# A change to a kernel

A Trainium2 kernel in raw Bass. Each change is traced through the code before it is run; then its result is given, and at the end why.

## The inputs

The reference program's inputs, by name, type and shape:

~~~text
x: float32 [8, 128, 256]
fside_S2_0: float32 [128]
ctx_2048: float32 [8, 128, 256]
mask_SxS2_bc0: bool [128, 128]
mask_BxS2_bk0: bool [8, 128]
L0_attn_Wq: float32 [256, 256]
L0_attn_Wk: float32 [256, 256]
L0_attn_Wv: float32 [256, 256]
L0_attn_Wo: float32 [256, 256]
L0_attn_bo: float32 [256]
L0_xattn_k: float32 [16, 256]
L0_ffn_shared_w1: float32 [2, 256, 176]
L0_ffn_shared_b1: float32 [2, 176]
L0_ffn_shared_w2: float32 [2, 176, 256]
L0_ffn_shared_b2: float32 [2, 256]
L0_ffn_routed_w1: float32 [16, 256, 176]
L0_ffn_routed_b1: float32 [16, 176]
L0_ffn_routed_w2: float32 [16, 176, 256]
L0_ffn_routed_b2: float32 [16, 256]
L0_ffn_centroids: float32 [16, 256]
L0_ffn_bias: float32 [16]
L1_attn_Wq: float32 [256, 256]
L1_attn_bq: float32 [256]
L1_attn_Wk: float32 [256, 256]
L1_attn_bk: float32 [256]
L1_attn_Wv: float32 [256, 256]
L1_attn_bv: float32 [256]
L1_attn_Wo: float32 [256, 256]
L1_attn_bo: float32 [256]
L1_xattn_Wq: float32 [256, 256]
L1_xattn_bq: float32 [256]
L1_xattn_Wk: float32 [64, 256]
L1_xattn_bk: float32 [64]
L1_xattn_Wv: float32 [64, 256]
L1_xattn_bv: float32 [64]
L1_xattn_Wo: float32 [256, 256]
L1_xattn_bo: float32 [256]
L1_ffn_router_w: float32 [32, 256]
L1_ffn_e_bias: float32 [32]
L1_ffn_W_gate: float32 [32, 256, 128]
L1_ffn_W_up: float32 [32, 256, 128]
L1_ffn_W_down: float32 [32, 128, 256]
L1_ffn_shared_gate: float32 [256, 256]
L1_ffn_shared_up: float32 [256, 256]
L1_ffn_shared_down: float32 [256, 256]
~~~

## The kernel

This version passes the check below. Parts that the changes do not touch are left out, as marked.

~~~python
from contextlib import ExitStack
import concourse.bass as bass
from concourse import mybir
from concourse.alu_op_type import AluOpType as ALU
ACT = mybir.ActivationFunctionType
AX = mybir.AxisListType
F32 = mybir.dt.float32
BF16 = mybir.dt.bfloat16
F16 = mybir.dt.float16
U8 = mybir.dt.uint8
U16 = mybir.dt.uint16
P = 128
B = 8
D = 256
DC = D // P
# ... lines 16 to 19 left out
HF = 512
NH = T // HF
CH, CI = 16, 8
NS, NR, FF, KR = 2, 16, 176, 4
# ... lines 24 to 27 left out
GROUP = 32
# ... lines 29 to 31 left out
SC = SLOTS // P
SCALE1 = 2.5
# ... lines 34 to 39 stand in the diff
        def sb(name, shape, dt=F32):
            return ctx.enter_context(nc.sbuf_tensor(name, shape, dt))
        sems = {}
        def S(name):
            if name not in sems:
                sems[name] = ctx.enter_context(nc.semaphore(name))
            return sems[name]
        X = sb("X", [P, B, D])
        xn = sb("xn", [P, B, D])
# ... lines 49 to 51 left out
        wr0 = sb("wr0", [P, 2048])
        WTs = [sb(f"WT{i}", [P, 4, DC, D]) for i in range(2)]
        ident = sb("ident", [P, P])
        identb = sb("identb", [P, P], BF16)
        identh = sb("identh", [P, P], F16)
        causal = sb("causal", [P, P], BF16)
        chgroup = sb("chgroup", [P, P])
        before = sb("before", [P, P], BF16)
        onesb = sb("onesb", [P, P], BF16)
        slot_iota = sb("slot_iota", [P, CAP])
        bbc = sb("bbc", [P, 5, D])
# ... lines 63 to 70 left out
        stats = sb("stats", [P, B, 6])
        mv = sb("mv", [P, B, 2])
# ... lines 73 to 80 stand in the diff
        W2 = R1[:, DC * F0:DC * F0 + NB0 * D].rearrange("p (k d) -> p k d", k=NB0)
# ... lines 82 to 103 stand in the diff
        ub = R2[:, 6144:8192].rearrange("p (b d) -> p b d", b=B)
        wb = R2[:, 12288:14336].rearrange("p (b d) -> p b d", b=B)
# ... lines 106 to 140 left out
        gp1 = wr0[:, 1704:1704 + B * 13].rearrange("p (b e) -> p b e", b=B)
        m81 = wr0[:, 1808:1872].rearrange("p (b e) -> p b e", b=B)
# ... lines 143 to 151 stand in the diff
        big1 = pb1[:, 0:128].rearrange("p (g a) -> p g a", a=2)
        small1 = pb1[:, 128:256].rearrange("p (g a) -> p g a", a=2)
        t1 = pb1[:, 256:320]
        t2 = pb1[:, 320:448].rearrange("p (g a) -> p g a", a=2)
# ... lines 156 to 168 left out
        EW16 = [two_experts(t_) for t_ in (
# ... lines 170 to 174 left out
            PT[:, :, :].rearrange("p a k -> p (a k)"))]
        PS = ctx.enter_context(nc.psum_tensor("PS", [P, 8, 512], F32))
# ... lines 177 to 194 stand in the diff
        def job_list(c):
            one = [(0, 0), (0, 1), (1, 0)] + ([] if c is CROSS else [(1, 1)])
# ... lines 197 to 206 stand in the diff
        GE = 4
        NGR = E1 // GE
# ... lines 209 to 211 left out
        def _(sp):
            tot = {}
            def load(dst, src, sem, **kw):
                tot[sem] = tot.get(sem, 0) + 16
                sp.dma_start(dst, src, **kw).then_inc(S(sem), 16)
# ... lines 217 to 223 left out
            def stack(c):
                scr = qk_scr[ATTENTIONS.index(c)]
                dv = c["dv"]
                tiles = 4 if c is CROSS else 2
                pitch = P // tiles
                for half in range(NH):
                    ts = slice(half * HF, (half + 1) * HF)
                    sp.wait_ge(S(f"att_parked{half}"), past(c, "parked") + 64)
                    for tile in range(tiles):
                        for w, parts in ((0, (0, 0, 1)), (1, (2, 3, 2))):
                            for term, part in enumerate(parts):
                                row = pitch * tile + dv * term
                                if w == 1 and c is CROSS:
                                    src = scr[part, 0:64, ts].rearrange("(g d) t -> d g t", g=8)
                                else:
                                    src = scr[part, :, ts].rearrange("(g s d) t -> s d g t", g=8, s=tiles)[tile]
                                dst = (QS, c["KS"])[w]
                                sp.dma_start(dst[row:row + dv, :, ts], src).then_inc(S(f"att_stacked{half}"), 16)
            stack(SELF0)
            sp.wait_ge(S("att_s"), 2 * B)
# ... lines 244 to 251 stand in the diff
            sp.wait_ge(S("att_proj"), 2 * B)
            load(WTs[1][:, :, :, :], A["wt_s1"], "w_s1")
            for e in range(E1):
                if e == WRING:
                    stack(CROSS)
                if e >= WRING and e % GE == 0:
                    sp.wait_ge(S("cwA_lo"), (e - WRING) // GE + 1)
# ... lines 259 to 266 left out
        def _(pool):
            chain = [0]
            def link(ins):
                chain[0] += 1
                ins.then_inc(S("pool_chain"), 1)
                pool.wait_ge(S("pool_chain"), chain[0])
            g = nc.gpsimd
            link(g.memset(mhalf[:, :], -0.5))
# ... lines 275 to 282 stand in the diff
                        rstd_of(stage, b)
                    if b >= 1 and then:
# ... lines 285 to 292 left out
            g.affine_select(out=ident[:, :], in_=ident[:, :], compare_op=ALU.not_equal, fill=1.0, base=0,
                            pattern=[[-1, P]], channel_multiplier=1).then_inc(S("const"), 1)
            def add_row(c, stage, b):
# ... lines 296 to 326 stand in the diff
            g.tensor_copy(identh[:, :], ident[:, :]).then_inc(S("const"), 1)
            band(chgroup, chgroup[:, :].rearrange("p (a i) -> p a i", a=CH), 0, CI - 1,
                 [[-CI, CH], [0, CI]]).then_inc(S("const"), 1)
            link(g.memset(onesb[:, :], 1.0))
            g.affine_select(out=before[:, :], in_=onesb[:, :], compare_op=ALU.is_ge, fill=0.0, base=-1,
# ... lines 332 to 338 stand in the diff
                if h >= 2:
# ... lines 340 to 354 left out
            for half in range(NH):
                pool.wait_ge(S("xn16_hi"), half + 1)
                ts = slice(half * HF, (half + 1) * HF)
                pool.wait_ge(S("x_flat"), B)
                g.tensor_tensor(xn16[:, 1, :, ts], xnT[:, :, ts], xn16[:, 0, :, ts], ALU.subtract).then_inc(S("xn16_lo"), 1)
            for i in range(NH * NB0):
# ... lines 361 to 363 left out
                g.tensor_tensor(w1s[:, i % 4, 1, :, 0:m], W1[:, :, blk * P:blk * P + m], w1s[:, i % 4, 0, :, 0:m],
                                ALU.subtract).then_inc(S("w16_lo"), 1)
                g.tensor_tensor(w2s[0:m, i % 4, 1, :], W2[0:m, blk, :], w2s[0:m, i % 4, 0, :],
                                ALU.subtract).then_inc(S("w16_lo"), 1)
                if i == NB0 + 2:
# ... lines 369 to 376 stand in the diff
                pool.wait_ge(S("xs_hi"), b + 1)
                g.tensor_tensor(xs[1][:, b, :], xn[:, b, :], xs[0][:, b, :], ALU.subtract).then_inc(S("xs_lo"), 1)
            for j in range(NH * DC):
                half, ic = divmod(j, DC)
                pool.wait_ge(S("s_up"), j + 1)
                g.tensor_tensor(hs[:, ic, half * HF:(half + 1) * HF], gact[:, j % 2, :], uact[:, j % 2, :],
                                ALU.mult).then_inc(S("hs"), 1)
# ... lines 384 to 389 left out
        def _(act):
            s = nc.scalar
            chain = [0]
            def link(ins):
                chain[0] += 1
                ins.then_inc(S("act_chain"), 1)
                act.wait_ge(S("act_chain"), chain[0])
# ... lines 397 to 402 left out
            def park(c, half):
                scr = qk_scr[ATTENTIONS.index(c)]
                ts = slice(half * HF, (half + 1) * HF)
# ... lines 406 to 413 left out
            def attention(c, stage):
                n, H, dv, upb = c["n"], c["H"], c["dv"], c["upb"]
                cross = n == "ax"
                xnt(stage)
                act.wait_ge(S("small"), 16)
                for i, (half, w, cc) in enumerate(job_list(c)):
                    m = 64 if cross and w else P
                    act.wait_ge(S("att_qk_ps"), past(c, "qk_ps") + i + 1)
                    s.activation(pair[0:m, 2 * w, cc, half * HF:(half + 1) * HF], bank(i % 4, parts=m), ACT.Identity,
                                 bias=bcol[0:m, c["qb"], 2 * w + cc:2 * w + cc + 1]).then_inc(S("att_qk_hi"), 1)
# ... lines 424 to 455 stand in the diff
            act.dma_start(bbc[:, :, :], A["rows"]).then_inc(S("rows"), 16)
            attention(SELF0, 0)
            xnt(1)
            xnt(2)
            for half in range(NH):
                act.wait_ge(S("xnT_ready"), 2 * B + (half + 1) * B // NH)
                ts = slice(half * HF, (half + 1) * HF)
# ... lines 463 to 531 left out
            for k in range(SC):
                act.wait_ge(S("Y_ps"), k + 1)
                s.activation(Y2[:, 0, k, :], bank(4 + k % 4, D), ACT.Copy,
                             scale=wslot[:, k:k + 1]).then_inc(S("y_hi"), 1)
        @block.vector
        def _(dve):
            v = nc.vector
            chain = [0]
            def link(ins):
# ... lines 541 to 559 stand in the diff
                if stage < 5:
                    dve.wait_ge(S("x_updated"), stage * B + b + 1)
                    variance(b)
# ... lines 563 to 583 stand in the diff
                for i, (half, w, cc) in enumerate(job_list(c)):
                    m = 64 if cross and w else P
                    ts = slice(half * HF, (half + 1) * HF)
                    dve.wait_ge(S("att_qk_hi"), past(c, "qk_hi") + i + 1)
# ... lines 588 to 635 stand in the diff
            for b in range(B):
                v.scalar_tensor_tensor(ub[:, b, :], xn[:, b, :], skip[:, 0:1], CT[:, b, :], ALU.mult,
                                       ALU.mult).then_inc(S("ub"), 1)
            for b in range(B):
                dve.wait_ge(S("skip_ps"), b + 1)
                v.tensor_tensor(wb[:, b, :], CT[:, b, :], bank(4 + b % 2, 256), ALU.mult).then_inc(S("wb_ready"), 1)
            for h in range(CH):
                for m in range(DC):
# ... lines 644 to 647 left out
                    v.tensor_tensor(z, bank(i % 4).rearrange("p (b i j) -> p b i j", b=B, i=CI),
                                    x1.unsqueeze(3).broadcast_to([P, B, CI, CI]), ALU.mult).then_inc(S("z"), 1)
                    dve.wait_ge(S("z"), i + 1)
                    v.tensor_reduce(oT[:, m, :].rearrange("p (b c) -> p b c", b=B)[:, :, h * CI:(h + 1) * CI],
                                    z.rearrange("p b i j -> p b j i"), AX.X, ALU.add).then_inc(S("oT"), 1)
# ... lines 653 to 661 stand in the diff
            link(v.tensor_tensor(sc0[:, :, 0:NR], rs0, bias0[:, :].unsqueeze(1).broadcast_to([P, B, NR]), ALU.add))
# ... lines 663 to 678 left out
            for part in range(3):
                lo = part * GROUP + NS
# ... lines 681 to 685 left out
            for i in range(NH * NB0):
# ... lines 687 to 695 left out
                v.tensor_tensor(hg16[0:m, i % 3, 1, :], hg[0:m, i % 2, :], hg16[0:m, i % 3, 0, :],
                                ALU.subtract).then_inc(S("hg16"), 1)
                if i % NB0 == NB0 - 1:
                    half = i // NB0
                    dve.wait_ge(S("down0"), i + 1)
# ... lines 701 to 709 stand in the diff
            link(v.memset(mk1[:, :, E1:36], NEG))
# ... lines 711 to 811 left out
        def _(pe):
            PRODUCTS = ((0, 0), (0, 1), (1, 0))
            def mm(o_, l, r, start, stop):
                return nc.tensor.matmul(o_, l, r, start=start, stop=stop)
            def tr(o_, i_):
                k = i_.shape[0]
                return nc.tensor.transpose(o_, i_, ident[0:k, 0:k])
            def xnt(stage):
                for b in range(B):
# ... lines 821 to 824 left out
                    for cc in range(DC):
                        ins = tr(PS[:, TURN[stage] + b % 2, cc * P:(cc + 1) * P], xn[:, b, cc * P:(cc + 1) * P])
                    ins.then_inc(S("xnT_ps"), 1)
# ... lines 828 to 834 stand in the diff
                src = ctxT if cross else xnT
                pe.wait_ge(S("xnT_ready"), stage * B + B)
                for i, (half, w, cc) in enumerate(job_list(c)):
                    m = 64 if cross and w else P
                    if i >= 4:
                        pe.wait_ge(S("att_qk"), past(c, "qk") + i - 3)
                    for dc in range(DC):
                        ins = mm(bank(i % 4, parts=m), WT[:, w, dc, cc * P:cc * P + m],
                                 (src if w else xnT)[:, dc, half * HF:(half + 1) * HF], dc == 0, dc == 1)
# ... lines 844 to 932 stand in the diff
                    pe.wait_ge(S("wb_ready"), b - 1)
                mm(bank(4 + b % 2, 256), chgroup[:, :], ub[:, b, :], True, True).then_inc(S("skip_ps"), 1)
# ... lines 935 to 969 left out
            def up(i):
                half, blk = divmod(i, NB0)
                m = P if blk < NB0 - 1 else LAST0
                ts = slice(half * HF, (half + 1) * HF)
# ... lines 974 to 1014 left out
            WT = WTs[1]
            pe.wait_ge(S("w_s1"), 16)
            for j in range(NH * DC):
                half, ic = divmod(j, DC)
                ts = slice(half * HF, (half + 1) * HF)
                if j >= 2:
                    pe.wait_ge(S("s_up"), j - 1)
                for w in range(2):
                    for dc in range(DC):
# ... lines 1024 to 1030 stand in the diff
                    mm(o_, onesb[:, :], selb1[:, b2, :], b2 == 0, False)
                ins = mm(o_, before[:, :], selb1[:, b, :], b == 0, True)
# ... lines 1033 to 1050 left out
            def turn_onehots(k):
# ... lines 1052 to 1055 left out
                o_ = PS[:, 6 + k % 2, :].bitcast(F16)
# ... lines 1057 to 1104 left out
            for b in range(B):
                if b >= 4:
                    pe.wait_ge(S("x_updated"), 5 * B + b - 3)
                o_ = bank(b % 4, D)
# ... lines 1109 to 1116 left out
def lay_out(a):
    import numpy as np
    def wt(*ws):
# ... lines 1120 to 1140 left out
    rows = np.zeros((P, 5, D), np.float32)
# ... lines 1142 to 1152 left out
    gate, up = (a[f"L1_ffn_W_{n}"].reshape(E1, DC, P, I1).transpose(2, 0, 1, 3).reshape(P, E1, DC * I1)
                for n in ("gate", "up"))
# ... lines 1155 to 1165 stand in the diff
        small=small, rows=rows, toe=toe, sel=sel.reshape(3 * GROUP, F0),
        w1=w1.transpose(1, 0, 2).reshape(DC, P, F0).transpose(1, 0, 2),
# ... lines 1168 to 1185 left out
~~~

## The check

Each version is built for the chip and then run in the instruction-level simulator with its race detector on. The run must end, and the outputs must be finite and agree with the reference within bounds. A version can fail by a data race, a semaphore race, a deadlock, NaN or inf, wrong values, a read of memory that it has not written, or a refusal by the build. The simulator fills memory that was never written with NaN and refuses most reads of bytes that still belong to an earlier tile.

## Change 1, to the kernel above

~~~diff
--- before.py
+++ after.py
@@ -34,6 +34,7 @@
 ESPAN = [(0, 11), (11, 22), (22, 32)]
 WRING = 16
 NSMALL = 157 + NB0
+NMASK = B * P + P
 def decoder_kernel(nc, A, out):
     ctx = ExitStack()
     with ctx:
@@ -73,8 +74,10 @@
         rstd = sb("rstd", [P, B])
         veps = sb("veps", [P, B])
         mhalf = sb("mhalf", [P, 1])
-        mx = sb("mx", [P, 2, 8])
-        rec = sb("rec", [P, 2, 32])
+        mx = sb("mx", [P, 4, 8], BF16)
+        rec = sb("rec", [P, 2, 8])
+        nT = sb("nT", [P, 2, 2 * P])
+        negidb = sb("negidb", [P, P], BF16)
         b2cat = sb("b2cat", [NE0, D])
         R1 = sb("R1", [P, DC * F0 + NB0 * D])
         W1 = R1[:, 0:DC * F0].rearrange("p (c f) -> p c f", c=DC)
@@ -82,22 +85,20 @@
         EW = R1[:, 0:WRING * 3 * D].rearrange("p (e w) -> p e w", e=WRING)
         R2 = sb("R2", [P, 16384])
         pair = R2[:, 0:4096].bitcast(F16).rearrange("p (s c t) -> p s c t", s=4, c=DC)
-        Ph = R2[:, 0:2048].bitcast(F16).rearrange("p (n h k) -> p n h k", n=4, h=8)
-        Pl = R2[:, 2048:4096].bitcast(F16).rearrange("p (n h k) -> p n h k", n=4, h=8)
+        PTm = R2[:, 0:4096].rearrange("p (n h q) -> p n h q", n=4, h=8)
         QS = R2[:, 4096:8192].bitcast(F16).rearrange("p (g t) -> p g t", g=8)
         KSa = R1[:, 4096:8192].bitcast(F16).rearrange("p (g t) -> p g t", g=8)
         KSb = R2[:, 8192:12288].bitcast(F16).rearrange("p (g t) -> p g t", g=8)
-        VH = R2[:, 12288:13376].bitcast(F16)
-        VL = R2[:, 13376:14464].bitcast(F16)
-        V16 = [v_.rearrange("p (b h e) -> p b h e", b=B, h=16) for v_ in (VH, VL)]
-        V8 = [v_[:, 0:B * 72].rearrange("p (b h e) -> p b h e", b=B, h=8) for v_ in (VH, VL)]
+        VC = R2[:, 12288:12288 + B * 272].rearrange("p (b w) -> p b w", b=B)
         Toe = R2[:, 8192:12288].rearrange("p (h l) -> p h l", h=CH)
         xmask = R2[:, 14464:14464 + B * P // 2].bitcast(BF16).rearrange("p (b k) -> p b k", b=B)
         att = R2[:, 14976:14976 + 2 * D].rearrange("p (n d) -> p n d", n=2)
-        vf = att
         attT = R2[:, 15488:15488 + D].rearrange("p (c t) -> p c t", c=DC)
-        mk8 = R2[:, 15744:16000].bitcast(U8).rearrange("p (b k) -> p b k", b=B)
-        mq8 = R2[:, 16000:16032].bitcast(U8)
+        m8 = R2[:, 15744:15744 + NMASK // 4].bitcast(U8)
+        mk8 = m8[:, 0:B * P].rearrange("p (b k) -> p b k", b=B)
+        mq8 = m8[:, B * P:B * P + P]
+        LMs = R2[:, 12288:13312].bitcast(BF16).rearrange("p (n h k) -> p n h k", n=2, h=8)
+        LMx = wr0[:, 0:1024].bitcast(BF16).rearrange("p (n h k) -> p n h k", n=2, h=8)
         kv = R2[:, 0:2048].rearrange("p (n c t) -> p n c t", n=2, c=DC)
         zb = R2[:, 2048:4096].rearrange("p (n t) -> p n t", n=4)
         oT = R2[:, 4096:6144].rearrange("p (c t) -> p c t", c=DC)
@@ -143,9 +144,10 @@
         mg1 = wr0[:, 1872:1936].rearrange("p (b e) -> p b e", b=B)
         su1 = wr0[:, 1936:1944]
         rc1 = wr0[:, 1944:1952]
-        Pb = sb("Pb", [P, 2, 8, P])
-        PT = sb("PT", [P, 4, 4 * P])
-        PTh = PT[:, :, :].rearrange("p a k -> p (a k)").bitcast(F16).rearrange("p (n s k) -> p n s k", n=2, s=2)
+        VP = sb("VP", [P, 4096])
+        VS = VP[:, :].rearrange("p (b h e) -> p b h e", b=B, h=16)
+        Pb = VP[:, 0:2048].rearrange("p (a h k) -> p a h k", a=2, h=8)
+        PT = VP[:, 2048:4096].rearrange("p (a k) -> p a k", a=4)
         xs = [PT[:, 2 * n:2 * n + 2, :].rearrange("p a k -> p (a k)").bitcast(F16).rearrange("p (b d) -> p b d", b=B)
               for n in range(2)]
         pb1 = Pb[:, 1, :, :].rearrange("p h k -> p (h k)")
@@ -177,18 +179,18 @@
         def bank(i, n=512, parts=P):
             return PS[0:parts, i, 0:n]
         qk_scr = [nc.dram_tensor(f"qk_scr{i}", (4, D, T), F16, kind="Internal").ap() for i in range(3)]
-        SELF0 = dict(n="a0", H=16, dv=16, upb=2, wt=0, sc=0.25, qb=0, vb=None, ob=0, KS=KSa)
-        SELF1 = dict(n="a1", H=16, dv=16, upb=2, wt=1, sc=0.25, qb=1, vb=1, ob=2, KS=KSb)
-        CROSS = dict(n="ax", H=32, dv=8, upb=4, wt=0, sc=float(8.0 ** -0.5), qb=2, vb=3, ob=4, KS=KSb)
+        SELF0 = dict(n="a0", LM=LMs, H=16, dv=16, upb=2, wt=0, sc=0.25, qb=0, vb=None, ob=0, KS=KSa)
+        SELF1 = dict(n="a1", LM=LMs, H=16, dv=16, upb=2, wt=1, sc=0.25, qb=1, vb=1, ob=2, KS=KSb)
+        CROSS = dict(n="ax", LM=LMx, H=32, dv=8, upb=4, wt=0, sc=float(8.0 ** -0.5), qb=2, vb=3, ob=4, KS=KSb)
         ATTENTIONS = [SELF0, SELF1, CROSS]
         def past(c, event):
             total = 0
             for a in ATTENTIONS[:ATTENTIONS.index(c)]:
                 units = a["upb"] * B
-                total += {"qk_ps": jobs(a), "qk_hi": jobs(a), "qk": jobs(a), "ones": 1,
+                total += {"qk_ps": jobs(a), "qk_hi": jobs(a), "qk": jobs(a),
                           "stacked": 16 * 12 * (2 if a is CROSS else 1), "parked": 16 * 4,
-                          "s": units, "sub": units, "exph": units, "exp": units, "pl": units, "pv": units,
-                          "pt": units, "ptl": units, "pt_ps": 2 * units}.get(event, B)
+                          "s": units, "st": units, "pv": units, "nT": units, "t1": units, "att": units,
+                          "lm": units, "mx": 2 * units, "exp": 2 * units}.get(event, B)
             return total
         def jobs(c):
             return NH * (3 if c is CROSS else 4)
@@ -197,10 +199,12 @@
             return [(half, w, cc) for half in range(NH) for w, cc in one]
         def unit_heads(c, u):
             if c is CROSS:
-                rp, gh = divmod(u % 4, 2)
+                gh, rp = divmod(u % 4, 2)
                 return [(4 * (4 * gh + j) + 2 * rp + k, 32 * (2 * rp + k), 24, 4 * gh + j)
                         for k in range(2) for j in range(4)]
             return [(8 * (u % 2) + 2 * j + k, 64 * k, 48, 4 * (u % 2) + j) for k in range(2) for j in range(4)]
+        def mask_of(c, b):
+            return xmask[:, b, :] if c is CROSS else causal[:, :]
         def kv_head(c, h):
             return h // 4 if c["n"] == "ax" else h
         TURN = [0, 2, 4, 0, 0, 0]
@@ -244,8 +248,7 @@
             load(W1[:, :, :], A["w1"], "w_e0")
             load(W2[:, :, :], A["w2"], "w_e0")
             load(b2cat[:, :], A["b2"], "b_e0")
-            load(mq8[:, :], A["mask_q"], "b_ax")
-            load(mk8[:, :, :], A["mask_k"], "b_ax")
+            load(m8[:, :], A["masks"], "b_ax")
             sp.wait_ge(S("att_proj"), B)
             load(WTs[0][:, :, :, :], A["wt_ax"], "w_ax")
             stack(SELF1)
@@ -275,8 +278,9 @@
             def rstd_of(stage, b):
                 pool.wait_ge(S("var_ready"), stage * B + b + 1)
                 link(g.tensor_scalar(veps[:, b:b + 1], mv[:, b, 1:2], EPS, None, ALU.add))
-                g.tensor_tensor(rstd[:, b:b + 1], veps[:, b:b + 1], mhalf[:, :],
-                                ALU.pow).then_inc(S("rstd_ready"), 1)
+                link(g.tensor_tensor(rstd[:, b:b + 1], veps[:, b:b + 1], mhalf[:, :], ALU.pow))
+                g.tensor_scalar(xn[:, b, :], X[:, b, :], mv[:, b, 0:1], rstd[:, b:b + 1], ALU.subtract,
+                                ALU.mult).then_inc(S("ln_done"), 1)
             def rstds(stage, then=None, first=0):
                 for b in range(B + 1):
                     if first <= b < B:
@@ -296,31 +300,31 @@
                 pool.wait_ge(S("rows"), 16)
                 pool.wait_ge(S("ln_done"), stage * B + b + 1)
                 g.tensor_tensor(X[:, b, :], X[:, b, :], bbc[:, c["ob"], :], ALU.add).then_inc(S("x_biased"), 1)
-            def low_parts(c, next_stage, then=None):
-                cross = c is CROSS
-                V, nkv, dv = (V8, 8, 8) if cross else (V16, 16, 16)
-                for b in range(B):
-                    pool.wait_ge(S("att_vh"), past(c, "vh") + b + 1)
-                    g.tensor_tensor(V[1][:, b, :, 0:dv], vf[:, b % 2, 0:nkv * dv].rearrange("p (h e) -> p h e", h=nkv),
-                                    V[0][:, b, :, 0:dv], ALU.subtract).then_inc(S("att_v"), 1)
+            def masks(c, next_stage, then=None):
                 upb = c["upb"]
                 U = upb * B
-                for u in range(U + 9):
-                    if u < U:
-                        pool.wait_ge(S("att_exp"), past(c, "exp") + u + 1)
-                        if u >= 4:
-                            pool.wait_ge(S("att_pt_ps"), past(c, "pt_ps") + 2 * (u - 3))
-                        g.tensor_tensor(Pl[:, u % 4, :, :], Pb[:, u % 2, :, :], Ph[:, u % 4, :, :],
-                                        ALU.subtract).then_inc(S("att_pl"), 1)
-                    if 0 <= u - 7 < U and (u - 7) % upb == upb - 1:
-                        rstd_of(next_stage, (u - 7) // upb)
-                    if 0 <= u - 9 < U and (u - 9) % upb == upb - 1 and then:
-                        then((u - 9) // upb)
+                if c is CROSS:
+                    pool.wait_ge(S("xmask"), 1)
+                for t in range(U + 9):
+                    if t < U:
+                        pool.wait_ge(S("att_mx"), past(c, "mx") + 2 * t + 1)
+                        if t >= 2:
+                            pool.wait_ge(S("att_st"), past(c, "st") + t - 1)
+                        g.tensor_tensor(c["LM"][:, t % 2, 0:4, :],
+                                        mx[:, t % 4, 0:4].unsqueeze(2).broadcast_to([P, 4, P]),
+                                        mask_of(c, t // upb).unsqueeze(1).broadcast_to([P, 4, P]),
+                                        ALU.subtract).then_inc(S("att_lm0"), 1)
+                    u = t - 8
+                    if 0 <= u < U and u % upb == upb - 1:
+                        rstd_of(next_stage, u // upb)
+                        if then:
+                            then(u // upb)
             rstds(0, lambda b: add_row(SELF0, 0, b))
             link(g.memset(identb[:, :], 0.0))
             g.affine_select(out=identb[:, :], in_=identb[:, :], compare_op=ALU.not_equal, fill=1.0, base=0,
                             pattern=[[-1, P]], channel_multiplier=1).then_inc(S("const"), 1)
             pool.wait_ge(S("const"), 1)
+            g.tensor_scalar(negidb[:, :], ident[:, :], -1.0, None, ALU.mult).then_inc(S("const"), 1)
             link(g.memset(causal[:, :], 0.0))
             g.affine_select(out=causal[:, :], in_=causal[:, :], compare_op=ALU.is_ge, fill=NEG, base=0,
                             pattern=[[-1, P]], channel_multiplier=1).then_inc(S("const"), 1)
@@ -332,7 +336,7 @@
                             pattern=[[1, P]], channel_multiplier=-1).then_inc(S("const"), 1)
             g.iota(slot_iota[:, :], pattern=[[1, CAP]], base=-1000, channel_multiplier=0,
                    allow_small_or_imprecise_dtypes=True).then_inc(S("const"), 1)
-            low_parts(SELF0, 1)
+            masks(SELF0, 1)
             pool.wait_ge(S("xnT_ready"), 2 * B)
             pool.wait_ge(S("ctx_loaded"), 32)
             for h in range(CH):
@@ -369,8 +373,8 @@
                     for b in range(B // NH):
                         rstd_of(3, b)
             rstds(3, lambda b: add_row(SELF1, 3, b), first=B // NH)
-            low_parts(SELF1, 4, lambda b: add_row(CROSS, 4, b))
-            low_parts(CROSS, 5)
+            masks(SELF1, 4, lambda b: add_row(CROSS, 4, b))
+            masks(CROSS, 5)
             pool.wait_ge(S("att_proj"), 3 * B)
             band(slot_of, slot_of, 0, CAP - 1, [[P, SC], [-CAP, E1]]).then_inc(S("slot_of"), 1)
             for b in range(B):
@@ -424,32 +428,30 @@
                     if i == jobs(c) // NH:
                         park(c, 0)
                 park(c, 1)
-                V, nkv = (V8, 8) if cross else (V16, 16)
-                for b in range(B):
-                    act.wait_ge(S("att_vf"), past(c, "vf") + b + 1)
-                    s.activation(V[0][:, b, :, 0:dv], vf[:, b % 2, 0:nkv * dv].rearrange("p (h e) -> p h e", h=nkv),
-                                 ACT.Copy).then_inc(S("att_vh"), 1)
                 U = upb * B
                 for half in range(NH):
                     act.wait_ge(S(f"att_parked{half}"), past(c, "parked") + 64)
-                for u in range(U + 8):
-                    t = u - 3
-                    if 0 <= t < U:
-                        if t >= 2:
-                            act.wait_ge(S("att_pv"), past(c, "pv") + t - 1)
-                        act.wait_ge(S("att_pt_ps"), past(c, "pt_ps") + 2 * t + 2)
-                        s.activation(PTh[:, t % 2, 1, :], PS[:, 5, :].bitcast(F16), ACT.Copy).then_inc(S("att_ptl"), 1)
-                    if u < U:
-                        act.wait_ge(S("att_sub"), past(c, "sub") + u + 1)
+                for t in range(U + 7):
+                    u = t - 2
+                    if 0 <= u < U:
+                        act.wait_ge(S("att_st"), past(c, "st") + u + 1)
                         if u >= 4:
-                            act.wait_ge(S("att_pt_ps"), past(c, "pt_ps") + 2 * (u - 3) - 1)
-                        s.activation(Ph[:, u % 4, :, :], Pb[:, u % 2, :, :], ACT.Exp, scale=c["sc"]).then_inc(S("att_exph"), 1)
-                        act.wait_ge(S("att_exph"), past(c, "exph") + u + 1)
-                        s.activation(Pb[:, u % 2, :, :], Pb[:, u % 2, :, :], ACT.Exp, scale=c["sc"]).then_inc(S("att_exp"), 1)
-                    f = u - 6
-                    if f >= 0 and f < U and f % upb == upb - 1:
-                        act.wait_ge(S("att_attT_ps"), past(c, "attT_ps") + f // upb + 1)
-                        s.activation(attT[:, :, :], bank(7, 256).rearrange("p (c t) -> p c t", c=DC),
+                            act.wait_ge(S("att_pv"), past(c, "pv") + u - 3)
+                        for k in range(2):
+                            s.activation(PTm[:, u % 4, 4 * k:4 * k + 4, :],
+                                         bank(2 + (2 * u + k) % 3).rearrange("p (h q) -> p h q", h=4),
+                                         ACT.Exp, scale=c["sc"]).then_inc(S("att_exp"), 1)
+                    u = t - 4
+                    if 0 <= u < U:
+                        act.wait_ge(S("att_pv"), past(c, "pv") + u + 1)
+                        if u >= 2:
+                            act.wait_ge(S("att_t1"), past(c, "t1") + u - 1)
+                        w = P if cross else 2 * P
+                        s.activation(nT[:, u % 2, 0:w], bank(5, w), ACT.Copy).then_inc(S("att_nT"), 1)
+                    u = t - 6
+                    if 0 <= u < U and u % upb == upb - 1:
+                        act.wait_ge(S("att_t2"), past(c, "t2") + u // upb + 1)
+                        s.activation(attT[:, :, :], bank(6, 256).rearrange("p (c t) -> p c t", c=DC),
                                      ACT.Copy).then_inc(S("att_attT"), 1)
             act.dma_start(WTs[0][:, :, :, :], A["wt_a0"]).then_inc(S("w_a0"), 16)
             act.dma_start(small[:, :], A["small"]).then_inc(S("small"), 16)
@@ -541,19 +543,9 @@
                 chain[0] += 1
                 ins.then_inc(S("dve_chain"), 1)
                 dve.wait_ge(S("dve_chain"), chain[0])
-            pending = []
             def variance(b):
                 link(v.bn_stats(stats[:, b, :], X[:, b, :]))
                 v.bn_aggr(mv[:, b, :], stats[:, b, :]).then_inc(S("var_ready"), 1)
-                pending.append(b)
-            def normalize():
-                while pending:
-                    b = pending.pop(0)
-                    rstds_seen[0] += 1
-                    dve.wait_ge(S("rstd_ready"), rstds_seen[0])
-                    v.tensor_scalar(xn[:, b, :], X[:, b, :], mv[:, b, 0:1], rstd[:, b:b + 1], ALU.subtract,
-                                    ALU.mult).then_inc(S("ln_done"), 1)
-            rstds_seen = [0]
             def update(b, stage, src):
                 x = X[:, b, :]
                 v.tensor_tensor(x, x, src, ALU.add).then_inc(S("x_updated"), 1)
@@ -563,21 +555,18 @@
             for b in range(B):
                 dve.wait_ge(S(f"x_loaded{b}"), 16)
                 variance(b)
-                if b >= 1:
-                    first = pending.pop()
-                    normalize()
-                    pending.append(first)
-            normalize()
             def attention(c, stage):
                 n, H, dv, upb = c["n"], c["H"], c["dv"], c["upb"]
                 cross = n == "ax"
-                V, nkv = (V8, 8) if cross else (V16, 16)
-                v.memset(V[0][:, :, :, dv:dv + 1], 1.0)
-                v.memset(V[1][:, :, :, dv:dv + 1], 0.0).then_inc(S("att_ones"), 1)
+                if c is SELF0:
+                    v.memset(VS[:, :, :, dv:2 * dv], 1.0)
+                if cross:
+                    link(v.memset(VC, 0.0))
+                    v.memset(VC[:, :, 16:272].rearrange("p b (h e) -> p b h e", h=8)[:, :, :, 8:16], 1.0)
                 dve.wait_ge(S("rows"), 16)
                 dve.wait_ge(S("small"), 16)
                 if cross:
-                    dve.wait_ge(S("b_ax"), 32)
+                    dve.wait_ge(S("b_ax"), 16)
                     link(v.tensor_tensor(xmask[:, :, :], mk8[:, :, :],
                                          mq8[:, :].unsqueeze(1).broadcast_to([P, B, P]), ALU.max))
                     v.tensor_scalar(xmask[:, :, :], xmask[:, :, :], NEG, None, ALU.mult).then_inc(S("xmask"), 1)
@@ -588,48 +577,60 @@
                     v.scalar_tensor_tensor(pair[0:m, 2 * w + 1, cc, ts], bank(i % 4, parts=m),
                                            bcol[0:m, c["qb"], 2 * w + cc:2 * w + cc + 1],
                                            pair[0:m, 2 * w, cc, ts], ALU.add, ALU.subtract).then_inc(S("att_qk"), 1)
+                nkv = 8 if cross else 16
                 for b in range(B):
                     dve.wait_ge(S("att_v_ps"), past(c, "v_ps") + b + 1)
-                    if b >= 2:
-                        dve.wait_ge(S("att_v"), past(c, "v") + b - 1)
+                    if cross:
+                        to = VC[:, b, 16:272].rearrange("p (h e) -> p h e", h=8)[:, :, 0:dv]
+                    else:
+                        to = VS[:, b, :, 0:dv]
+                    of = bank(4 + b % 2, nkv * dv).rearrange("p (h e) -> p h e", h=nkv)
                     if c["vb"] is None:
-                        v.tensor_copy(vf[:, b % 2, :], bank(4 + b % 2, nkv * dv)).then_inc(S("att_vf"), 1)
+                        v.tensor_copy(to, of).then_inc(S("att_v"), 1)
                     else:
-                        v.tensor_tensor(vf[:, b % 2, 0:nkv * dv], bank(4 + b % 2, nkv * dv), bbc[:, c["vb"], 0:nkv * dv],
-                                        ALU.add).then_inc(S("att_vf"), 1)
+                        v.tensor_tensor(to, of, bbc[:, c["vb"], 0:nkv * dv].rearrange("p (h e) -> p h e", h=nkv),
+                                        ALU.add).then_inc(S("att_v"), 1)
                 U = upb * B
-                for u in range(U + 8):
-                    f = u - 5
-                    if 0 <= f < U and f % upb == upb - 1:
-                        b = f // upb
-                        o = bank(6, H * (dv + 1)).rearrange("p (h e) -> p h e", h=H)
-                        dve.wait_ge(S("att_pv"), past(c, "pv") + f + 1)
-                        link(v.reciprocal(rec[:, b % 2, 0:H], o[:, :, dv]))
-                        v.tensor_tensor(att[:, b % 2, :].rearrange("p (h e) -> p h e", h=H), o[:, :, 0:dv],
-                                        rec[:, b % 2, 0:H].unsqueeze(2).broadcast_to([P, H, dv]),
+                for t in range(U + 8):
+                    if t < U:
+                        dve.wait_ge(S("att_s"), past(c, "s") + t + 1)
+                        if t >= 4:
+                            dve.wait_ge(S("att_st"), past(c, "st") + t - 3)
+                        for k in range(2):
+                            v.tensor_reduce(mx[:, t % 4, 4 * k:4 * k + 4], bank(k).rearrange("p (h k) -> p h k", h=4),
+                                            AX.X, ALU.max).then_inc(S("att_mx"), 1)
+                        dve.wait_ge(S("att_mx"), past(c, "mx") + 2 * t + 2)
+                        if t >= 2:
+                            dve.wait_ge(S("att_st"), past(c, "st") + t - 1)
+                        v.tensor_tensor(c["LM"][:, t % 2, 4:8, :],
+                                        mx[:, t % 4, 4:8].unsqueeze(2).broadcast_to([P, 4, P]),
+                                        mask_of(c, t // upb).unsqueeze(1).broadcast_to([P, 4, P]),
+                                        ALU.subtract).then_inc(S("att_lm1"), 1)
+                    u = t - 5
+                    if 0 <= u < U:
+                        b = u // upb
+                        dve.wait_ge(S("att_t1"), past(c, "t1") + u + 1)
+                        r = rec[:, u % 2, :]
+                        if cross:
+                            gh, rp = divmod(u % 4, 2)
+                            o = bank(7, P).rearrange("p (j k e) -> p j k e", j=4, k=2)
+                            r = r.rearrange("p (j k) -> p j k", j=4)
+                            to = att[:, b % 2, gh * P:(gh + 1) * P].rearrange("p (j r k d) -> p j r k d", j=4, r=2, k=2)[:, :, rp]
+                        else:
+                            o = bank(7, 2 * P).rearrange("p (k j e) -> p j k e", j=4, k=2)
+                            r = r.rearrange("p (j k) -> p j k", j=4)
+                            to = att[:, b % 2, u % 2 * P:(u % 2 + 1) * P].rearrange("p (j k d) -> p j k d", j=4, k=2)
+                        if u % upb == 0 and b >= 2:
+                            dve.wait_ge(S("att_t2"), past(c, "t2") + b - 1)
+                        link(v.reciprocal(r, o[:, :, :, dv]))
+                        v.tensor_tensor(to, o[:, :, :, 0:dv], r.unsqueeze(3).broadcast_to([P, 4, 2, dv]),
                                         ALU.mult).then_inc(S("att_att"), 1)
-                    if u < U:
-                        sc = PS[:, 2 * (u % 2):2 * (u % 2) + 2, :].rearrange("p a (h k) -> p (a h) k", h=4)
-                        dve.wait_ge(S("att_s"), past(c, "s") + u + 1)
-                        link(v.tensor_reduce(mx[:, u % 2, :], sc, AX.X, ALU.max))
-                        if u >= 2:
-                            dve.wait_ge(S("att_pl"), past(c, "pl") + u - 1)
-                        v.tensor_tensor(Pb[:, u % 2, :, :], sc, mx[:, u % 2, :].unsqueeze(2).broadcast_to([P, 8, P]),
-                                        ALU.subtract).then_inc(S("att_sub"), 1)
-                    t = u - 3
-                    if 0 <= t < U:
-                        if t >= 2:
-                            dve.wait_ge(S("att_pv"), past(c, "pv") + t - 1)
-                        dve.wait_ge(S("att_pt_ps"), past(c, "pt_ps") + 2 * t + 1)
-                        v.tensor_copy(PTh[:, t % 2, 0, :], PS[:, 4, :].bitcast(F16)).then_inc(S("att_pt"), 1)
-                    normalize()
-                    f = u - 7
-                    if 0 <= f < U and f % upb == upb - 1:
-                        b = f // upb
+                    u = t - 7
+                    if 0 <= u < U and u % upb == upb - 1:
+                        b = u // upb
                         dve.wait_ge(S("att_proj"), past(c, "proj") + b + 1)
                         dve.wait_ge(S("x_biased"), [0, 0, 0, 1, 2][stage] * B + b + 1)
-                        update(b, stage, PS[:, 7, 256:512])
-                normalize()
+                        update(b, stage, PS[:, 6, 256:512])
             attention(SELF0, 0)
             dve.wait_ge(S("ctx_loaded"), 32)
             dve.wait_ge(S("ln_done"), 2 * B)
@@ -653,9 +654,7 @@
             for b in range(B):
                 dve.wait_ge(S("convT_ps"), b + 1)
                 dve.wait_ge(S("x_skip"), b + 1)
-                normalize()
                 update(b, 1, bank(6 + b % 2, 256))
-            normalize()
             v.memset(sc0[:, :, NR:20], NEG).then_inc(S("pad0"), 1)
             link(v.memset(G3[:, :, :], 0.0))
             dve.wait_ge(S("score0"), 1)
@@ -701,9 +700,7 @@
                     for t in range(4):
                         b = 4 * half + t
                         dve.wait_ge(S("x_flat"), b + 1)
-                        normalize()
                         update(b, 2, bank(4 + t, 256))
-            normalize()
             attention(SELF1, 3)
             attention(CROSS, 4)
             v.memset(gs1[:, :, NG1:13], NEG)
@@ -828,7 +825,6 @@
             def attention(c, stage):
                 n, H, dv, upb = c["n"], c["H"], c["dv"], c["upb"]
                 cross = n == "ax"
-                V = V8 if cross else V16
                 WT = WTs[c["wt"]]
                 xnt(stage)
                 pe.wait_ge(S(f"w_{n}"), 16)
@@ -844,89 +840,105 @@
                     ins.then_inc(S("att_qk_ps"), 1)
                 for b in range(B):
                     if b >= 2:
-                        pe.wait_ge(S("att_vf"), past(c, "vf") + b - 1)
+                        pe.wait_ge(S("att_v"), past(c, "v") + b - 1)
                     w = 64 if cross else D
                     for dc in range(DC):
                         ins = mm(bank(4 + b % 2, w), src[:, dc, b * P:(b + 1) * P], WT[:, 2, dc, 0:w], dc == 0, dc == 1)
                     ins.then_inc(S("att_v_ps"), 1)
                 per_half = 384 if cross else 192
-                def scores(u):
+                def mask(u):
                     b = u // upb
                     if u % (upb * B // NH) == 0:
                         pe.wait_ge(S(f"att_stacked{u // (upb * B // NH)}"), past(c, "stacked") + per_half)
-                    if u >= 2:
-                        pe.wait_ge(S("att_sub"), past(c, "sub") + u - 1)
-                    p0 = 2 * (u % 2)
-                    mask = xmask[:, b, :] if cross else causal[:, :]
+                    m_ = mask_of(c, b)
                     for k in range(2):
-                        mm(bank(p0 + k), identb[:, :], mask.unsqueeze(1).broadcast_to([P, 4, P]), True, False)
-                    ts = slice(b * P, (b + 1) * P)
+                        if u >= 1:
+                            pe.wait_ge(S("att_mx"), past(c, "mx") + 2 * u + k - 1)
+                        mm(bank(k), identb[:, :], m_.unsqueeze(1).broadcast_to([P, 4, P]), True, False)
+                def scores(u):
+                    ts = slice(u // upb * P, (u // upb + 1) * P)
                     for j in range(4):
                         for k in range(2):
                             _, row, rows, idx = unit_heads(c, u)[4 * k + j]
-                            ins = mm(PS[:, p0 + k, j * P:(j + 1) * P], QS[row:row + rows, idx, ts],
+                            ins = mm(PS[:, k, j * P:(j + 1) * P], QS[row:row + rows, idx, ts],
                                      c["KS"][row:row + rows, idx, ts], False, j == 3)
                     ins.then_inc(S("att_s"), 1)
-                def transposes(u):
-                    for k, src_ in ((0, Ph), (1, Pl)):
-                        pe.wait_ge(S(("att_exph", "att_pl")[k]), past(c, ("exph", "pl")[k]) + u + 1)
-                        if u >= 1:
-                            pe.wait_ge(S(("att_pt", "att_ptl")[k]), past(c, ("pt", "ptl")[k]) + u)
-                        dst = PS[:, 4 + k, :].bitcast(F16)
-                        for j in range(8):
-                            ins = nc.tensor.transpose(dst[:, j * P:(j + 1) * P], src_[:, u % 4, j, :], identh[:, :])
-                        ins.then_inc(S("att_pt_ps"), 1)
+                def less_max(u):
+                    for k in range(2):
+                        i = 2 * u + k
+                        pe.wait_ge(S(f"att_lm{k}"), past(c, "lm") + u + 1)
+                        if i >= 3:
+                            pe.wait_ge(S("att_exp"), past(c, "exp") + i - 2)
+                        for j in range(4):
+                            mm(PS[:, 2 + i % 3, j * P:(j + 1) * P],
+                               c["LM"][:, u % 2, 4 * k + j, :], negidb[:, :], j == 0, False)
+                def scores_by_key(u):
+                    ts = slice(u // upb * P, (u // upb + 1) * P)
+                    for j in range(4):
+                        for k in range(2):
+                            _, row, rows, idx = unit_heads(c, u)[4 * k + j]
+                            ins = mm(PS[:, 2 + (2 * u + k) % 3, j * P:(j + 1) * P], c["KS"][row:row + rows, idx, ts],
+                                     QS[row:row + rows, idx, ts], False, j == 3)
+                    ins.then_inc(S("att_st"), 1)
                 def pv(u):
                     b = u // upb
-                    if u % upb == 0 and b >= 1:
-                        pe.wait_ge(S("att_att"), past(c, "att") + b)
-                    pe.wait_ge(S("att_pt"), past(c, "pt") + u + 1)
-                    pe.wait_ge(S("att_ptl"), past(c, "ptl") + u + 1)
-                    for j, (h, _, _, _) in enumerate(unit_heads(c, u)):
-                        o_ = PS[:, 6, h * (dv + 1):(h + 1) * (dv + 1)]
-                        hi = PTh[:, u % 2, 0, j * P:(j + 1) * P]
-                        lo = PTh[:, u % 2, 1, j * P:(j + 1) * P]
-                        vh, vl = V[0][:, b, kv_head(c, h), :], V[1][:, b, kv_head(c, h), :]
-                        mm(o_, hi, vh, True, False)
-                        mm(o_, hi, vl, False, False)
-                        ins = mm(o_, lo, vh, False, True)
+                    pe.wait_ge(S("att_exp"), past(c, "exp") + 2 * u + 2)
+                    if u >= 1:
+                        pe.wait_ge(S("att_nT"), past(c, "nT") + u)
+                    for k in range(2):
+                        for j in range(4):
+                            h = unit_heads(c, u)[4 * k + j][0]
+                            if cross:
+                                w = 16 + 32 * kv_head(c, h) - 16 * k
+                                ins = mm(PS[32 * j:32 * j + 32, 5, 0:P], VC[:, b, w:w + 32],
+                                         PTm[:, u % 4, 4 * k + j, :], k == 0, k == 1)
+                            else:
+                                ins = mm(PS[32 * j:32 * j + 32, 5, k * P:(k + 1) * P], VS[:, b, h, :],
+                                         PTm[:, u % 4, 4 * k + j, :], True, True)
                     ins.then_inc(S("att_pv"), 1)
                 U = upb * B
-                pe.wait_ge(S("att_vf"), past(c, "vf") + B)
-                pe.wait_ge(S("att_ones"), past(c, "ones") + 1)
-                pe.wait_ge(S("const"), 4)
+                pe.wait_ge(S("att_v"), past(c, "v") + B)
+                pe.wait_ge(S("const"), 5)
                 if cross:
                     pe.wait_ge(S("xmask"), 1)
-                for u in range(U + 8):
-                    if u < U:
-                        scores(u)
-                    if 0 <= u - 3 < U:
-                        transposes(u - 3)
-                    if u == 4:
-                        pe.wait_ge(S("att_v"), past(c, "v") + B)
-                    if 0 <= u - 4 < U:
-                        pv(u - 4)
-                    f = u - 6
-                    if 0 <= f < U and f % upb == upb - 1:
-                        b = f // upb
-                        pe.wait_ge(S("att_att"), past(c, "att") + b + 1)
+                for t in range(U + 8):
+                    if 0 <= t - 2 < U:
+                        less_max(t - 2)
+                    u = t - 7
+                    if 0 <= u < U and u % upb == upb - 1:
+                        pe.wait_ge(S("att_attT"), past(c, "attT") + u // upb + 1)
+                        for cc in range(DC):
+                            ins = mm(PS[:, 6, 256:512], attT[:, cc, :], WT[:, 3, cc, :], cc == 0, cc == 1)
+                        ins.then_inc(S("att_proj"), 1)
+                    u = t - 6
+                    if 0 <= u < U and u % upb == upb - 1:
+                        b = u // upb
+                        pe.wait_ge(S("att_att"), past(c, "att") + u + 1)
                         if b >= 1:
                             pe.wait_ge(S("x_updated"), stage * B + b)
                         for cc in range(DC):
-                            ins = tr(PS[:, 7, cc * P:(cc + 1) * P], att[:, b % 2, cc * P:(cc + 1) * P])
-                        ins.then_inc(S("att_attT_ps"), 1)
-                    f = u - 7
-                    if 0 <= f < U and f % upb == upb - 1:
-                        b = f // upb
-                        pe.wait_ge(S("att_attT"), past(c, "attT") + b + 1)
-                        for cc in range(DC):
-                            ins = mm(PS[:, 7, 256:512], attT[:, cc, :], WT[:, 3, cc, :], cc == 0, cc == 1)
-                        ins.then_inc(S("att_proj"), 1)
+                            ins = tr(PS[:, 6, cc * P:(cc + 1) * P], att[:, b % 2, cc * P:(cc + 1) * P])
+                        ins.then_inc(S("att_t2"), 1)
+                    u = t - 5
+                    if 0 <= u < U:
+                        pe.wait_ge(S("att_nT"), past(c, "nT") + u + 1)
+                        if u >= 1:
+                            pe.wait_ge(S("att_att"), past(c, "att") + u)
+                        for k in range(1 if cross else 2):
+                            ins = tr(PS[:, 7, k * P:(k + 1) * P], nT[:, u % 2, k * P:(k + 1) * P])
+                        ins.then_inc(S("att_t1"), 1)
+                    if t < U:
+                        mask(t)
+                        scores(t)
+                    if 0 <= t - 2 < U:
+                        scores_by_key(t - 2)
+                    if 0 <= t - 4 < U:
+                        pv(t - 4)
             pe.wait_ge(S("const"), 1)
             attention(SELF0, 0)
             pe.wait_ge(S("ctx_loaded"), 32)
             xnt(1)
-            pe.wait_ge(S("const"), 5)
+            pe.wait_ge(S("const"), 6)
             for b in range(B):
                 pe.wait_ge(S("ub"), b + 1)
                 if b >= 2:
@@ -1024,7 +1036,7 @@
                         ins = mm(bank(4 + 2 * (j % 2) + w), WT[:, w, dc, ic * P:(ic + 1) * P], xnT[:, dc, ts], dc == 0, dc == 1)
                 ins.then_inc(S("s_ps"), 1)
             pe.wait_ge(S("selb1"), 1)
-            pe.wait_ge(S("const"), 7)
+            pe.wait_ge(S("const"), 8)
             for b in range(B):
                 o_ = PS[:, 3, b * E1:(b + 1) * E1]
                 for b2 in range(b):
@@ -1155,11 +1167,12 @@
     sel = np.zeros((3, GROUP, F0), np.uint16)
     for e in range(NE0):
         sel[:, e, e * FF:(e + 1) * FF] = 0x3F80
+    mq, mk = a["mask_SxS2_bc0"].view(np.uint8), a["mask_BxS2_bk0"].view(np.uint8)
+    masks = np.concatenate([np.broadcast_to(mk.reshape(1, B * P), (P, B * P)), mq], axis=1)
     return dict(
         x=a["x"].transpose(1, 0, 2), ctx=a["ctx_2048"].transpose(1, 0, 2),
         ctxT=a["ctx_2048"].reshape(T, DC, P).transpose(2, 1, 0),
-        mask_q=a["mask_SxS2_bc0"].view(np.uint8),
-        mask_k=np.broadcast_to(a["mask_BxS2_bk0"].view(np.uint8), (P, B, P)),
+        masks=masks,
         wt_a0=attn("L0_attn"), wt_a1=attn("L1_attn"), wt_ax=attn("L1_xattn"),
         wt_s1=wt(a["L1_ffn_shared_gate"], a["L1_ffn_shared_up"], a["L1_ffn_shared_down"],
                  np.zeros((1, D), np.float32)),
~~~

### Trace

1. Hunks in order.
 - `NMASK = B * P + P` = 1152.
 - `mx` becomes [P,4,8] BF16 and `rec` shrinks. `nT` (2048 B) and `negidb` (256 B) are new.
 - R2 views: `PTm` replaces `Ph`/`Pl`, `VC` and `LMs` replace `VH`/`VL`, and `m8` covers both masks. `LMx` lies on `wr0[:, 0:1024]`.
 - `VP` holds `VS`, and `Pb`/`PT` become views of it.
 - Attention dicts gain `LM`, and the `past` table is rewritten. In `unit_heads`, `gh, rp` are swapped.
 - SP: one mask load instead of two.
 - Pool: normalization moves into `rstd_of`; `low_parts` becomes `masks`; `negidb` is built.
 - ACT: exp straight from PSUM, an `nT` copy, and `attT` from bank 6.
 - DVE: `normalize` is gone; V goes directly to `VS`/`VC`; max, `lm1`, and division after the transposes.
 - PE: `mask`, `scores`, `less_max`, `scores_by_key`, `pv`, t1, t2, proj; `const` thresholds 4→5, 5→6, 7→8.
 - Host: a `masks` array.

2. Space. `VP` takes 16384 B, exactly the old `Pb` + `PT` (8192 + 8192). `mx` stays at 64 B, `rec` goes 256→64, `nT` adds 2048 and `negidb` adds 256. Net growth is 2112 B. The total cannot be formed because declarations are left out. Inside R2, `VC` ends at 12288 + 8·272 = 14464, where `xmask` starts, and `m8` ends at 15744 + 288 = 16032. These views fit.

3. `const`. Pool order is ident 1, identb 2, negidb 3, causal 4, identh 5, chgroup 6, before 7, slot_iota 8. The PE thresholds 5, 6 and 8 match. `negidb` reads `ident` after `pool.wait_ge(S("const"), 1)`, so it is written by then.

4. Arithmetic. `less_max` gives out[k,q] = −LM[q,k] = mask − mx. A bf16-rounded max is the same for every key of a row, so it cancels in the division. In `less_max`, start is `j == 0`: the Trainium skill's PSUM page says this clears the bits of the whole bank, so j = 1..3 overwrite and `scores_by_key` then adds. For `pv`, cross window k=0 starts at 16+32h and gives v, ones, zeros; k=1 starts 16 earlier and puts v at rows 16..23. The four j lie in different quadrants, so their start flags do not disturb one another.

5. Banks. `mask(u)` on bank k waits `att_mx` ≥ 2u+k−1, the reduce of unit u−1 on that bank. `less_max` piece i uses bank 2+i%3 and waits `att_exp` ≥ i−2, the exp of piece i−3. Unit 0 uses banks 2 and 3, and piece 2 uses bank 4. All QK and V evacuations precede through `pe.wait_ge(S("att_v"), past(c, "v") + B)`, which DVE reaches only after its QK jobs. Bank 5 waits `att_nT` and bank 7 waits `att_att`. The two row tiles k=0,1 write different banks. Closed.

6. Could the loop deadlock? At a middle trip t=10, PE runs less_max(8), which needs `lm0` and `lm1` of Pool and DVE trip 8. t1(5) needs `nT`(5) from ACT trip 9, which needs pv(5) of PE trip 9. DVE trip 10 waits `att_st` ≥ 9, which is by_key(8) in PE trip 10 after scores(10). DVE's update at trip t waits proj, which PE issues in trip t before scores. Pool trip t waits `var_ready` from DVE trip t−1. No cycle appears. Last trips: U=16, DVE and PE run to t=23, where u=16 is out of range, and the last proj is at t=22. Closed.

7. Slots. `mx[t%4]` is rewritten after `att_st` ≥ t−3, when unit t−4 has been consumed. `LM[t%2]` is rewritten after `att_st` ≥ t−1, when unit t−2 has finished. `PTm[u%4]` waits `att_pv` ≥ u−3. `nT[u%2]` waits `att_t1` ≥ u−1. Closed.

8. Normalization on Pool. `link` on the `pow` completes rstd before the `tensor_scalar` reads it. The next DVE write of X[b] follows work that read the normalized xn, gated on `ln_done`. Closed as far as the printed lines go.

9. Who still reads K, and when is that memory reused? `scores_by_key` is a new reader: `c["KS"][row:row + rows, idx, ts]`. For SELF0 that is `KSa = R1[:, 4096:8192]`. In the earlier kernel only `scores` read it, and `att_s` counted exactly those reads. SP has the unchanged line `sp.wait_ge(S("att_s"), 2 * B)`, directly followed by `load(W1[:, :, :], A["w1"], "w_e0")` and `load(W2[:, :, :], A["w2"], "w_e0")`. W1 is `R1[:, 0:DC * F0]`, and W2 continues from `DC * F0` for NB0·D columns. Together they fill R1, so they cover 4096..8191 whatever F0 is.

10. Run the tail of SELF0, U = 16. PE trip 15 issues less_max(13), t1(10), mask(15), scores(15), by_key(13), pv(11). The increment of scores(15) brings `att_s` to 16 = 2·B, and SP starts W1 and W2. by_key(13) comes after it in PE order. by_key(14) runs in trip 16, after less_max(14), and by_key(15) in trip 17. These read all idx 0..7 of KSa at blocks 6 and 7 (13//2 = 6, 14//2 = 15//2 = 7).

11. Can another wait hold the loads? The other SP waits before it in stack(SELF0) concern parked scratch. `att_proj` ≥ B comes only after these loads. `att_st`, the semaphore that marks the end of the K reads, is not awaited by SP there. The DMA write and the by_key reads therefore have no ordering between them, on every schedule. The overlap is in bytes: K block 7 is t = 896..1023 of each fp16 row g, inside R1 columns 4096..8191.

12. QS and KSb: stack(SELF1) and stack(CROSS) wait on their own `att_parked`, whose chain passes through PE's later QK jobs, after every by_key of the preceding attention in PE order. Only the SELF0 reuse of R1 is exposed. `VS` ones must survive to SELF1 under the `Pb`/`PT` views, and `LMx` needs `wr0` free; the lines that could break either are left out.

13. Weighing. The R1 overwrite is certain to be unordered, in the first attention. The bf16 reduce and the 2112 B of growth remain smaller build risks. The forecast is that the race detector reports the W1/W2 load against the PE reads of KSa in `scores_by_key` for units 13 to 15.

Verdict before the run: it fails with a data race (chance of passing: 4 in 100).

### Result

The version failed with a data race.

~~~text
RaceCondition: Single-core race (core 0)
WRITE(R1) without proper synchronization with prior op READ(R1) which is PE instruction #553, but this WRITE is only synchronized with PE instructions through #552. The current op is SDMA packets on HWDGE queue of SP (qSPDynamicHW) engines 0,1,2,3,4,5,6,7,8,9,10,11,12,13,14,15 (#38 on engine 0).
Prior Instruction I-4925 :  PE Matmult out=[dt.float32@PS_set+2048:[[4096, 128], [1, 128]]] in=[dt.float16@R2_set+13056:[[32768, 48], [1, 128]], dt.float16@R1_set+13056:[[25472, 48], [1, 128]]] start_tensor_calc=False stop_tensor_calc=False tile_size=(64, 128) tile_position=(0, 0) 
Current Instruction I-93 :  SP DMACopy out=[dt.float32@R1_set+6336:[[12736, 128], [1, 6400]]] in=[dt.float32@in_w2_dram_set:[[6400, 128], [1, 6400]]] queue=qSPDynamicHW mode=Copy oob_is_err=True cce_op=AluOpType.bypass single_packet=False ant_dge_precooked=True  update:S[w_e0]+=16
~~~

## Trying a fix

Steps 9 to 11 found this. The WRITE at R1 column 6336 is the W2 load; PE #553 is the first matmul of `scores_by_key(13)`, reading row 4, t = 768. A repair must hold both loads until `att_st` has counted all sixteen units.

~~~diff
--- before.py
+++ after.py
@@ -245,5 +245,5 @@
                                 sp.dma_start(dst[row:row + dv, :, ts], src).then_inc(S(f"att_stacked{half}"), 16)
             stack(SELF0)
-            sp.wait_ge(S("att_s"), 2 * B)
+            sp.wait_ge(S("att_st"), 2 * B)
             load(W1[:, :, :], A["w1"], "w_e0")
             load(W2[:, :, :], A["w2"], "w_e0")
~~~

`att_st` rises on the last matmul of each unit, so 16 follows every read of KSa. The PE reaches it without W1 or W2, and later increments follow the counted ones on the same engine, so no deadlock or semaphore race appears. The risk lies in faults the early stop hid: `LMx` on `wr0`, the ones of `VS` kept until SELF1, and the cross windows of `VC`. Chance of passing: 82 in 100.

The patched version passed the check.

The run confirms that waiting for `att_st` orders both loads after the last read of `KSa`; the patched version was not run on a chip. It cures the fault and keeps the whole change. It gives up the overlap of the loads with the last by-key units, and W1 alone could start after unit 14: the message puts the start of W2 at column 6336, and below it lie only idx 0..3 and the first 384 tokens of idx 4, which unit 15 does not read. The try's sentence that a repair must hold both loads for all sixteen units is therefore too strict for W1. The risks named for `LMx`, the ones of `VS` and the windows of `VC` did not show in the check.

## Why change 1 failed

A wait covers only the work up to the increment it counts; this follows from the code and is borne out by the message. In the earlier kernel only `scores` read K, so `att_s` protected the loads into R1.

A chip is exposed as well: the Trainium skill's big-picture page calls unsynchronised concurrent access to the same memory a real hazard, and weights could replace K mid-read (not run).

The trace in hindsight. Steps 9 to 11 decided it. Step 10 overstates one detail: of units 13 to 15, only unit 13 reads block 6, and it reads idx 4..7 there (idx 0..3 of block 6 belong to unit 12), so all idx 0..7 are read only at block 7. Its list for PE trip 15 also leaves out the t2 transposes of batch 4 (t - 6 = 9). Neither point changes the verdict. The result settles step 13's build doubts, since the bf16 reduce and the 2112 B of growth built, and both stand in the patched version. Step 8 (X and xn ordering) and step 12 (`VS` ones, `wr0` for `LMx`) rested partly on left-out lines; the patched version shows no checker fault there. No second fault was named.

To carry over. When a change adds another reader of a buffer that is written again later, check that the waits guarding that write order it after the new reader's last read, not only after the old reader's.
